# A change to a kernel

A Trainium2 kernel in raw Bass. Each change is traced through the code before it is run; then its result is given, and at the end why.

## The inputs

From the reference program:

~~~python
kernel_name = 'mk_conv_seq_d2_conv_nchw64_r2_2a6a9c'
~~~

The reference program's inputs, by name, type and shape:

~~~text
x: float32 [8, 32, 128, 128]
L0_conv_conv_w: float32 [72, 32]
L0_conv_bn_gamma: float32 [72]
L0_conv_bn_beta: float32 [72]
L0_conv_bn_mean: float32 [72]
L0_conv_bn_var: float32 [72]
L0_conv_lamb_l: float32 [32]
L0_conv_lamb_h: float32 [32]
L0_conv_inside_all: float32 [32, 1, 1]
L1_conv_w1: float32 [32, 32, 20, 20]
~~~

## The kernel

This version passes the check below. Parts that the changes do not touch are left out, as marked.

~~~python
from contextlib import ExitStack
import numpy as np
import concourse.bass as bass
from concourse import mybir
N, C, H = 8, 32, 128
MODES = 20
GROUPS, TAPS = 8, 9
J, Q, S = 4, 3, 2
SQ = S * Q
PLANE = SQ * MODES
HALFP = Q * MODES
HALF = 33
NW = 2 * HALF
NF = MODES + 1
TRIPLES = 12
BPAD = 32
REACH = 4
SLOTS = 12
EDGE = SLOTS - 1
LANES = MODES + 1
MAIN = EDGE * LANES
NTAB = MAIN + 9
FILTERS = GROUPS * TAPS
KROWS = 80
FREQ = ([2, 1, 0, 19, 18, 3, 4, 5, 15, 16, 17], [6, 7, 8, 12, 13, 14, 9, 10, 11, None, None])
FORWARD = ((2, -1), (5, 1), (0, 1), (6, 1))
MIRROR = ((2, 1), (10, -1), (5, -1), (8, -1))
DC_SLOT = 2
O_LT = 0
O_RU = O_LT + 2 * 64
O_BT = O_RU + 4 * 64
O_L = O_BT + N * N
O_EYE = O_L + 6 * 64
O_EX = O_EYE + 4 * C
O_TW = O_EX + J * PLANE
O_LH = O_TW + 2 * NW
O_TURN = O_LH + 3 * H
NC128 = O_TURN + S * Q * C
P_TAB = 0
P_OWN = 4 * NTAB
P_LH = P_OWN + 3 * C
P_BN = P_LH + 3 * C
NPAR = P_BN + 4
def frequency(s, j, q):
    a = min(Q * j + q, MODES // 2)
    return a if s == 0 else (MODES - a) % MODES
def column(s, b):
    return b if s == 0 else (MODES - b) % MODES
def channel_order():
    return np.array([2 * (g * 8 + t * 4 + i) + e for t in range(2) for g in range(2)
                     for e in range(2) for i in range(4)])
def gaussian():
    k = np.exp(-0.5 * np.arange(-REACH, REACH + 1, dtype=np.float32) ** 2)
    return (k / k.sum()).astype(np.float64)
def blur_matrix(n):
    k = gaussian()
    m = np.zeros((n, n))
    for o in range(n):
        for i in range(2 * REACH + 1):
            m[o, min(max(o + i - REACH, 0), n - 1)] += k[i]
    return m
def constants():
# ... lines 63 to 75 left out
    lt = np.tile(lt.reshape(H // 2, 2 * 64), (2, 1))
# ... lines 77 to 85 left out
    ru = np.tile(ru, (2, 1))
# ... lines 87 to 162 left out
    tw = np.tile(tw.reshape(2, 2 * BPAD, NW).transpose(1, 0, 2).reshape(2 * BPAD, 2 * NW), (2, 1))
# ... lines 164 to 178 left out
    for s in range(S):
        for q in range(Q):
            at = O_TURN + (s * Q + (q if s == 0 else Q - 1 - q)) * C
            wide[q * C:(q + 1) * C, at:at + C] = blur_matrix(C).T[:, order]
    narrow = np.zeros((KROWS, P_LH), np.float32)
    narrow[:, P_TAB:P_OWN] = tab.reshape(KROWS, -1)
    group = channel_order() // (C // GROUPS)
    narrow[:FILTERS, P_OWN:P_OWN + C] = (np.arange(FILTERS) // TAPS)[:, None] == group[None]
    narrow[FILTERS, P_OWN + C:P_OWN + 2 * C] = 1
    narrow[FILTERS + 1, P_OWN + 2 * C:P_LH] = -1
    return wide, narrow
def hartley_conv_kernel(nc, x, wide, narrow, conv_wt, mix_w, out):
    fp32 = mybir.dt.float32
    ALU = mybir.AluOpType
    ACT = mybir.ActivationFunctionType
    HC = C // 2
    RING = 3
    EARLY = 5
    NCOL = N + N - EARLY
    PER_BANK = 512 // (2 * J * NCOL)
    weight = blur_matrix(N)
    shared_at = np.cumsum(np.count_nonzero(weight[:, EARLY:], axis=1)).tolist()
    def view(ap, *dims):
        return bass.AP(tensor=ap.tensor, offset=ap.offset, ap=[ap.ap[0], *[list(d) for d in dims]])
    def from_(n, least):
        return not isinstance(n, int) or n >= least
    ctx = ExitStack()
    with ctx:
        def sb(name, shape):
            return ctx.enter_context(nc.sbuf_tensor(name, shape, fp32))
        def sem(name):
            return ctx.enter_context(nc.semaphore(name))
        x_ring = sb("x_ring", [128, RING, HC, 2, H])
        k_wide = sb("k_wide", [128, NC128])
        k_tab = sb("k_tab", [KROWS, NPAR])
        conv_sb = sb("conv_sb", [C, FILTERS])
        w_sb = sb("w_sb", [128, S * Q * MODES, C])
        y_sb = sb("y_sb", [128, 2, 8, 4, 32])
        spec = sb("spec", [128, 3, SLOTS, 32])
        prod = sb("prod", [128, 2, EDGE, LANES])
        edges = sb("edges", [128, 6, 32])
        edges_t = sb("edges_t", [128, 6, C])
        basis = sb("basis", [128, C])
        bn = sb("bn", [KROWS, 6])
        gain = sb("gain", [KROWS, 3, C])
        gmask = sb("gmask", [KROWS, C])
        lf = sb("lf", [96, 1])
        warm = sb("warm", [KROWS, 1])
        kb = sb("kb", [KROWS, C])
        parts = sb("parts", [128, 2, 3, HALFP])
# ... lines 229 to 236 left out
        ps = ctx.enter_context(nc.psum_tensor("ps", [128, 8, 512], fp32))
# ... lines 238 to 241 left out
        idle_ready, cleared = sem("idle_ready"), sem("cleared")
        s1_done, y_out, s2_done, spec_out = map(sem, ("s1_done", "y_out", "s2_done", "spec_out"))
        setup, root_done, logit_done, lf_done, kb_done, coef_done = map(
            sem, ("setup", "root_done", "logit_done", "lf_done", "kb_done", "coef_done"))
        edge_done, edges_out, prod_done, basis_done, basis_out, sums_done, parts_done = map(
            sem, ("edge_done", "edges_out", "prod_done", "basis_done", "basis_out", "sums_done", "parts_done"))
        spread_done, acc_done, placed, placed_act, placed_dve, share_step = map(
            sem, ("spread_done", "acc_done", "placed", "placed_act", "placed_dve", "share_step"))
        zeroed, mixin_dve, mixin_act, mix_done, mixed_act, mixed_dve = map(
            sem, ("zeroed", "mixin_dve", "mixin_act", "mix_done", "mixed_act", "mixed_dve"))
        gaps_zero, turned, modes_out, t_done, cols_act, cols_dve = map(
            sem, ("gaps_zero", "turned", "modes_out", "t_done", "cols_act", "cols_dve"))
        f_done, rows_act, rows_dve = map(sem, ("f_done", "rows_act", "rows_dve"))
        out_done = [sem(f"out_done{i}") for i in range(2)]
        B_Z, B_COEF, B_SMALL = 4, 6, 7
        AT_LOGIT, AT_BASIS, AT_SUM = 0, 16, 64
        B_T, B_F = 3, (5, 6, 7)
        B_TURN, B_MIX = 1, (0, 5, 6, 7)
        def const(offset, *dims):
            return view(k_wide[:, offset:offset + 1], *dims)
        block = ctx.enter_context(nc.Block())
        CHUNKS = [(s, r, 6 if s == 0 else 5) for s in range(3) for r in range(2)]
        PLACED = (1, 1, 2, 2, 3, 3)
        ROUND = 3
        @block.sync
        def _(sp):
            by_pair = x.rearrange("n (i e) (k r) w -> n (e k) i (r w)", e=2, r=2)
            def load(n, g):
                u = n % RING
                if n >= RING:
                    sp.wait_ge(s1_done, 2 * (n - RING) + g + 1)
                sp.dma_start(x_ring[:, u, 8 * g:8 * g + 8, :, :].rearrange("p i r w -> p i (r w)"),
                             by_pair[n, :, 8 * g:8 * g + 8, :]).then_inc(x_in[2 * u + g], 16)
# ... lines 275 to 277 left out
            sp.dma_start(k_tab[:, P_OWN:], narrow[:, P_OWN:]).then_inc(filter_in, 16)
            sp.dma_start(conv_sb[:, :], conv_wt).then_inc(filter_in, 16)
            load(1, 0)
            load(1, 1)
# ... lines 282 to 294 left out
            def store(n, u):
                for s in range(3):
                    sp.wait_ge(rows_act, n * ROUND + PLACED[2 * s])
                    sp.wait_ge(rows_dve, n * ROUND + PLACED[2 * s])
                    pairs = to_pair[bass.ds(n, 1), :, s:HC:3, :].rearrange("a q k e -> q (a k) e")
                    sp.dma_start(pairs, rows[:, u, s:HC:3, :, :].rearrange("q k r w -> q k (r w)")
                                 ).then_inc(out_done[u], 16)
# ... lines 302 to 309 left out
        def _(pe):
            def keep_busy(count):
                for _ in range(count):
                    nc.tensor.matmul(ps[:, 0, 0:256], idle[:, 0:128], idle[:, :], start=True, stop=True)
            def stage1(n, g):
                u = n % RING
                pe.wait_ge(x_in[2 * u + g], 16 * (n // RING + 1))
                if n > 0:
                    pe.wait_ge(y_out, 2 * (n - 1) + g + 1)
                for r in range(2):
                    for e in range(2):
                        rows_in = slice(64 * e, 64 * e + 64)
                        for t in range(2):
                            last = nc.tensor.matmul(ps[64 * t:64 * t + 64, 2 * g + e, :],
                                                    k_wide[rows_in, O_LT + 64 * r:O_LT + 64 * r + 64],
                                                    x_ring[rows_in, u, 8 * g + 4 * t:8 * g + 4 * t + 4, r, :],
                                                    start=(r == 0), stop=(r == 1))
                last.then_inc(s1_done, 1)
            def stage2(n, g):
                if n == 0 and g == 0:
                    pe.wait_ge(turn_in, 16)
                pe.wait_ge(y_out, 2 * n + g + 1)
                if n > 0 and g == 0:
                    pe.wait_ge(spec_out, n)
                for block_w in range(4):
                    for t in range(2):
                        rows_in = slice(64 * t, 64 * t + 64)
                        for half in range(2):
                            last = nc.tensor.matmul(
                                view(ps[64 * half:64 * half + 64, B_Z + t, 8 * g:8 * g + 1], (1, 8), (16, SLOTS)),
                                k_wide[rows_in, O_RU + 64 * block_w:O_RU + 64 * block_w + 64],
                                y_sb[rows_in, g, :, block_w, half * SLOTS:(half + 1) * SLOTS],
                                start=(block_w == 0), stop=(block_w == 3))
                last.then_inc(s2_done, 1)
            def logits(n):
                if n == 0:
                    pe.wait_ge(filter_in, 32)
                pe.wait_ge(spec_out, n + 1)
                if n > 0:
                    pe.wait_ge(parts_done, n if n < N - 2 else (n - 1))
                nc.tensor.matmul(ps[0:FILTERS, B_SMALL, AT_LOGIT:AT_LOGIT + 1], conv_sb[:, :],
                                 spec[0:C, n % 3, DC_SLOT, 0:1], start=True, stop=True).then_inc(logit_done, 1)
            def coefficients(n):
                if n == 0:
                    pe.wait_ge(table_in, 16)
                pe.wait_ge(kb_done, n + 1)
                if n > 0:
                    pe.wait_ge(prod_done, n)
                for quad in range(4):
                    last = nc.tensor.matmul(ps[32 * quad:32 * quad + 32, B_COEF, 0:NTAB], kb[:, :],
                                            k_tab[:, P_TAB + quad * NTAB:P_TAB + (quad + 1) * NTAB],
                                            start=True, stop=True)
                last.then_inc(coef_done, 1)
            def edge_sums(n):
                if n == 0:
                    pe.wait_ge(sums_in, 16)
                pe.wait_ge(edges_out, n + 1)
                if n >= N - 3:
                    pe.wait_ge(lf_done, min(n + 2, N))
                if n > 0:
                    pe.wait_ge(parts_done, n)
                for k in range(3):
                    for side in range(2):
                        i = 3 * side + k
                        last = nc.tensor.matmul(ps[64 * side:64 * side + 64, B_SMALL, AT_BASIS:AT_BASIS + C],
                                                const(O_L + 64 * i, (1, 64)), edges_t[:, i, :],
                                                start=(k == 0), stop=(k == 2))
                last.then_inc(basis_done, 1)
            def mode_sums(n):
                pe.wait_ge(prod_done, n + 1)
                pe.wait_ge(basis_out, n + 1)
                u = n % 2
                def out_at(j, lo, hi):
                    return ps[32 * j:32 * j + 32, B_SMALL, AT_SUM + lo:AT_SUM + hi]
                def plus_minus(half, sign):
                    return const(O_EYE + (half * 2 + sign) * C, (1, C))
                for j in range(J):
                    at, step = FORWARD[j]
                    nc.tensor.matmul(out_at(j, 0, PLANE), plus_minus(j // 2, 0),
                                     view(prod[:, u, at, 0:1], (0, 2), (step * LANES, Q), (1, MODES)),
                                     start=True, stop=False)
                for pl in range(2):
                    for j in range(J):
                        at, step = MIRROR[j]
                        nc.tensor.matmul(out_at(j, pl * HALFP, (pl + 1) * HALFP), plus_minus(j // 2, 1 - pl),
                                         view(prod[:, u, at, MODES:MODES + 1], (step * LANES, Q), (-1, MODES)),
                                         start=False, stop=False)
                for j in range(J):
                    last = nc.tensor.matmul(out_at(j, 0, PLANE), basis[:, :], const(O_EX + j * PLANE, (1, PLANE)),
                                            start=False, stop=True)
                last.then_inc(sums_done, 1)
            pe.wait_ge(idle_ready, 1)
            keep_busy(6)
            pe.wait_ge(tables_in, 16)
            for n in range(N):
                stage1(n, 0)
                if n > 2:
                    edge_sums(n - 3)
                if n > 0:
                    stage2(n - 1, 1)
                if n > 2:
                    mode_sums(n - 3)
                stage1(n, 1)
                if n > 1:
                    logits(n - 2)
                stage2(n, 0)
                if n > 1:
                    coefficients(n - 2)
            logits(N - 2)
            stage2(N - 1, 1)
            edge_sums(N - 3)
            coefficients(N - 2)
            mode_sums(N - 3)
            logits(N - 1)
            edge_sums(N - 2)
            coefficients(N - 1)
            mode_sums(N - 2)
            edge_sums(N - 1)
            mode_sums(N - 1)
            pe.wait_ge(rest_in, 16)
            keep_busy(2)
            for half in weights_in:
                pe.wait_ge(half, 16)
            pe.wait_ge(mixin_dve, 1)
            pe.wait_ge(mixin_act, 1)
            pe.wait_ge(placed, N - EARLY)
            pe.wait_ge(placed_dve, 1)
            pe.wait_ge(placed_act, 1)
            for b in range(MODES):
                at = (b % PER_BANK) * 2 * J * NCOL
                for q in range(Q):
                    for s in range(S):
                        last = nc.tensor.matmul(
                            view(ps[q * C:(q + 1) * C, B_MIX[b // PER_BANK], at:at + 1], (1, 2 * J * NCOL)),
                            w_sb[:, (s * Q + q) * MODES + b, :],
                            mixin[:, q * MODES + b, :, 1 - s:3 - s, :], start=(s == 0), stop=(s == 1))
                if b % PER_BANK == PER_BANK - 1 or b == MODES - 1:
                    last.then_inc(mix_done, 1)
            def turn(n):
                if shared_at[n] > 0:
# ... lines 450 to 452 left out
                for s in range(S):
                    for j in range(J):
                        here = [q for q in range(Q) if (Q * j + q <= MODES // 2 if s == 0
                                                        else 0 < Q * j + q < MODES // 2)]
                        a = Q * j + here[0] if s == 0 else MODES - (Q * j + here[-1])
                        first = here[0] if s == 0 else Q - 1 - here[-1]
                        for quad in range(4):
                            to = (a + quad % 2) * HC
                            at = O_TURN + (s * Q + first) * C + quad // 2 * HC
                            last = nc.tensor.matmul(
                                ps[32 * quad:32 * quad + 32, B_TURN + n % 2, to:to + len(here) * HC],
                                mixed[:, n, s * J + j, :],
                                view(k_wide[0:Q * C, at:at + 1], (C, len(here)), (1, HC)), start=True, stop=True)
                last.then_inc(turned, 1)
            def await_modes(n):
                pe.wait_ge(modes_out, n + 1)
                if from_(n, 1):
                    pe.wait_ge(cols_act, n)
                    pe.wait_ge(cols_dve, n)
            def to_columns(n, u):
                for t in range(TRIPLES // 2):
                    for g in range(2):
                        rows_in = slice(64 * g, 64 * g + 64)
                        for p in range(2):
                            last = nc.tensor.matmul(ps[64 * p:64 * p + 64, B_T + g, t * NW:(t + 1) * NW],
                                                    modes[rows_in, u, 3 * t * NF:3 * t * NF + 64],
                                                    k_wide[rows_in, O_TW + p * NW:O_TW + (p + 1) * NW],
                                                    start=True, stop=True)
                last.then_inc(t_done, 1)
            def to_rows(n, u, part, next_columns=False):
                if part == 0:
                    pe.wait_ge(cols_act, n + 1)
                    pe.wait_ge(cols_dve, n + 1)
                for k in range(3 * part, 3 * part + 3):
                    s, r, nt = CHUNKS[k]
                    if k >= 3:
                        pe.wait_ge(rows_dve if k % 2 == 0 else rows_act, n * ROUND + PLACED[k - 3])
                    elif from_(n, 1):
                        pe.wait_ge(rows_dve if k % 2 == 0 else rows_act, (n - 1) * ROUND + PLACED[k + 3])
                    if k == 2 and next_columns:
                        await_modes(n + 1)
                    for g in range(2):
                        last = nc.tensor.matmul(ps[64 * g:64 * g + 64, B_F[k % 3], 0:nt * NW],
                                                const(O_LH + s * H + r * H // 2, (1, H // 2)),
                                                cols[:, u, 6 * g:6 * g + nt, :], start=True, stop=True)
                    last.then_inc(f_done, 1)
            pe.wait_ge(gaps_zero, 1)
            pe.wait_ge(mixed_dve, 2)
# ... lines 501 to 506 left out
            for n in range(N):
# ... lines 508 to 512 left out
                to_rows(n, n % 2, 1)
        def place_modes(copy, u):
            return copy(view(modes[:, u, 0:1], (NF, HC), (1, NF)), view(ps[:, B_TURN + u, 0:1], (1, HC), (HC, NF)))
        def place_rows(copy, k, u):
            s, r, nt = CHUNKS[k]
            return copy(view(rows[:, u, s, r, 0:1], (3 * 2 * H, nt), (H - HALF, 2), (1, HALF)),
                        view(ps[:, B_F[k % 3], 0:1], (NW, nt), (HALF, 2), (1, HALF)))
        def unmix(copy, bank):
            b0, nb = bank * PER_BANK, min(PER_BANK, MODES - bank * PER_BANK)
            step = 2 * J * NCOL
            copy(view(mixed[:, 0, 0, b0:b0 + 1], (BPAD, J), (S * J * BPAD, NCOL), (1, nb)),
                 view(ps[0:Q * C, B_MIX[bank], 0:1], (2 * NCOL, J), (1, NCOL), (step, nb)))
            skip = 0
            if bank == 0:
                skip = 1
                copy(view(mixed[:, 0, J, 0:1], (BPAD, J), (S * J * BPAD, NCOL)),
                     view(ps[0:Q * C, B_MIX[bank], NCOL:NCOL + 1], (2 * NCOL, J), (1, NCOL)))
            first, at = MODES - b0 - skip, NCOL + skip * step
            return copy(view(mixed[:, 0, J, first:first + 1], (BPAD, J), (S * J * BPAD, NCOL), (-1, nb - skip)),
                        view(ps[0:Q * C, B_MIX[bank], at:at + 1], (2 * NCOL, J), (1, NCOL), (step, nb - skip)))
        def place_sums(j):
            part = slice(C * j, C * j + C)
            return nc.vector.tensor_copy(
                view(mixin[part, 0, j, 0, 0:1], (NCOL, 2), (J * 3 * NCOL, Q * MODES), (1, N)),
                view(acc[part, 0, 0:1], (Q * MODES, 2), (1, Q * MODES), (PLANE, N)))
        def place_minus_odd(j):
            part = slice(C * j, C * j + C)
            return nc.scalar.mul(view(mixin[part, 0, j, 2, 0:1], (J * 3 * NCOL, Q * MODES), (1, N)),
                                 view(acc[part, 0, 0:1], (1, Q * MODES), (PLANE, N)), -1.0)
        def place_raw(copy, n, j):
            part, at = slice(C * j, C * j + C), N + n - EARLY
            return copy(view(mixin[part, 0, j, 0, at:at + 1], (NCOL, 3), (J * 3 * NCOL, HALFP)),
                        parts[part, n % 2, :, :])
        @block.scalar
        def _(act):
            act.dma_start(k_wide[:, O_LT:O_RU], wide[:, O_LT:O_RU]).then_inc(tables_in, 16)
            def filters(n):
                act.wait_ge(logit_done, n + 1)
                nc.scalar.activation(lf[0:FILTERS, :], ps[0:FILTERS, B_SMALL, AT_LOGIT:AT_LOGIT + 1], ACT.Tanh,
                                     bias=bn[0:FILTERS, 5:6], scale=bn[0:FILTERS, 4:5]).then_inc(lf_done, 1)
                act.wait_ge(lf_done, n + 1)
                if n > 0:
                    act.wait_ge(coef_done, n)
                nc.scalar.mul(kb[:, :], gmask[:, :], lf[0:KROWS, :]).then_inc(kb_done, 1)
            def keep_basis(n):
                act.wait_ge(basis_done, n + 1)
                if n > 0:
                    act.wait_ge(sums_done, n)
                nc.scalar.copy(basis[:, :], ps[:, B_SMALL, AT_BASIS:AT_BASIS + C]).then_inc(basis_out, 1)
            def keep_parts(n):
                act.wait_ge(sums_done, n + 1)
                if 1 < n:
                    act.wait_ge(acc_done, min(n - 1, EARLY))
                if n - 2 >= EARLY:
                    act.wait_ge(placed, n - 1 - EARLY)
                done = nc.scalar.copy(view(parts[:, n % 2, 0, 0:1], (1, PLANE)),
                                      ps[:, B_SMALL, AT_SUM:AT_SUM + PLANE])
                if n >= EARLY:
                    done = nc.scalar.mul(parts[:, n % 2, 2, :], ps[:, B_SMALL, AT_SUM:AT_SUM + HALFP], -1.0)
                done.then_inc(parts_done, 1)
            act.wait_ge(setup, 1)
            nc.scalar.activation(bn[:, 1:2], bn[:, 0:1], ACT.Sqrt).then_inc(root_done, 1)
            act.wait_ge(root_done, 1)
            nc.scalar.activation(warm[:, :], bn[:, 1:2], ACT.Tanh)
            act.wait_ge(setup, 4)
            for n in range(N - 3):
                if n > 0:
                    keep_basis(n - 1)
                    keep_parts(n - 1)
                filters(n)
            keep_basis(N - 4)
            keep_parts(N - 4)
            filters(N - 3)
            filters(N - 2)
            keep_basis(N - 3)
            act.wait_ge(acc_done, EARLY)
            act.wait_ge(zeroed, 2)
            place_minus_odd(0)
            keep_parts(N - 3)
            filters(N - 1)
            keep_basis(N - 2)
            place_minus_odd(1)
            keep_parts(N - 2)
            keep_basis(N - 1)
            place_minus_odd(2)
            keep_parts(N - 1)
            place_minus_odd(3).then_inc(mixin_act, 1)
            act.wait_ge(parts_done, N)
            place_raw(nc.scalar.copy, N - 1, 0)
            place_raw(nc.scalar.copy, N - 1, 1).then_inc(placed_act, 1)
            for i in range(2):
                act.wait_ge(mix_done, 2 * i + 1)
                unmix(nc.scalar.copy, 2 * i).then_inc(mixed_act, 1)
            def modes_step(n, u):
                act.wait_ge(turned, n + 1)
                if from_(n, 2):
                    act.wait_ge(t_done, n - 1)
                place_modes(nc.scalar.copy, u).then_inc(modes_out, 1)
            def cols_step(n, u):
                act.wait_ge(t_done, n + 1)
                nc.scalar.copy(cols[:, u, 0:6, :], ps[:, B_T, 0:6 * NW]).then_inc(cols_act, 1)
            def rows_step(n, u, it, chunks):
                if from_(it, 1) and chunks[0] < 3:
                    act.wait_ge(out_done[u], it * 48)
                for k in chunks:
                    act.wait_ge(f_done, n * 6 + k + 1)
                    place_rows(nc.scalar.copy, k, u).then_inc(
                        rows_act, 1)
            def write_step(n, u, it):
                rows_step(n, u, it, (0, 2))
                cols_step(n + 1, 1 - u)
                modes_step(n + 2, u)
                rows_step(n, u, it, (4,))
# ... lines 626 to 638 left out
        def _(dve):
            tt = nc.vector.tensor_tensor
            nc.vector.memset(idle[:, :], 0.5).then_inc(idle_ready, 1)
            nc.vector.memset(lf[:, :], 1.0)
            nc.vector.memset(edges[:, :, :], 0.0).then_inc(cleared, 1)
            def turn_rows(n, g):
                dve.wait_ge(s1_done, 2 * n + g + 1)
                if n > 0:
                    dve.wait_ge(s2_done, 2 * (n - 1) + g + 1)
                nc.vector.transpose(view(y_sb[:, g, 0, 0, 0:1], (1, 1024)),
                                    view(ps[:, 2 * g, 0:1], (1, 1024))).then_inc(y_out, 1)
            def turn_columns(n):
                dve.wait_ge(s2_done, 2 * n + 2)
                if n > 2:
                    dve.wait_ge(prod_done, n - 2)
                nc.vector.transpose(view(spec[:, n % 3, 0, 0:1], (1, SLOTS * 32)),
                                    view(ps[:, B_Z, 0:1], (16, SLOTS), (512, 2), (1, 16))).then_inc(spec_out, 1)
            def products(n):
                u, v = n % 2, n % 3
                dve.wait_ge(coef_done, n + 1)
                dve.wait_ge(spec_out, n + 1)
                if n > 0:
                    dve.wait_ge(edges_out, n)
                else:
                    dve.wait_ge(cleared, 1)
                tt(edges[:, 0:3, 0:LANES + 2], view(spec[:, v, EDGE, 0:1], (0, 3), (1, LANES + 2)),
                   view(ps[:, B_COEF, MAIN:MAIN + 1], (1, 3), (0, LANES + 2)), ALU.mult)
                tt(view(edges[:, 3, 0:1], (32, 3), (EDGE, 2), (1, EDGE)),
                   view(spec[:, v, 0, LANES:LANES + 1], (0, 3), (1, 2), (32, EDGE)),
                   view(ps[:, B_COEF, MAIN + 3:MAIN + 4], (1, 3), (3, 2), (0, EDGE)), ALU.mult).then_inc(edge_done, 1)
                dve.wait_ge(edge_done, n + 1)
                if n > 0:
                    dve.wait_ge(basis_done, n)
                nc.vector.transpose(view(edges_t[:, 0, 0:1], (1, 6 * 32)),
                                    view(edges[:, 0, 0:1], (1, 6 * 32))).then_inc(edges_out, 1)
                if n > 1:
                    dve.wait_ge(sums_done, n - 1)
                tt(prod[:, u, :, :], spec[:, v, 0:EDGE, 0:LANES],
                   view(ps[:, B_COEF, 0:1], (LANES, EDGE), (1, LANES)), ALU.mult).then_inc(prod_done, 1)
            turn_rows(0, 0)
            turn_rows(0, 1)
            dve.wait_ge(filter_in, 32)
            def bn_at(i):
                return k_tab[:, P_BN + i:P_BN + i + 1]
            def row_of(i):
                return k_tab[:, P_LH + i * C:P_LH + (i + 1) * C]
            def own(i):
                return k_tab[:, P_OWN + i * C:P_OWN + (i + 1) * C]
            nc.vector.tensor_scalar(bn[:, 0:1], bn_at(3), 1e-5, None, ALU.add).then_inc(setup, 1)
            nc.vector.scalar_tensor_tensor(gain[:, 0, :], row_of(2), 1.0, row_of(0), op0=ALU.add, op1=ALU.mult)
            tt(gain[:, 1, :], row_of(2), row_of(0), ALU.mult)
            nc.vector.scalar_tensor_tensor(gain[:, 2, :], row_of(1), 1.0, own(1), op0=ALU.add,
                                           op1=ALU.mult).then_inc(setup, 1)
            dve.wait_ge(setup, 2)
            tt(gain[:, 0, :], gain[:, 0, :], own(0), ALU.mult)
            tt(gain[:, 1, :], gain[:, 1, :], own(2), ALU.mult)
            dve.wait_ge(root_done, 1)
            nc.vector.reciprocal(bn[:, 2:3], bn[:, 1:2]).then_inc(setup, 1)
            dve.wait_ge(setup, 3)
            tt(bn[:, 3:4], bn[:, 2:3], bn_at(0), ALU.mult)
            tt(gmask[:, :], gain[:, 0, :], gain[:, 1, :], ALU.add).then_inc(cleared, 1)
            dve.wait_ge(cleared, 2)
            tt(gmask[:, :], gmask[:, :], gain[:, 2, :], ALU.add)
            nc.vector.tensor_scalar(bn[:, 4:5], bn[:, 3:4], 1.0 / (H * H), None, ALU.mult)
            tt(bn[:, 0:1], bn[:, 3:4], bn_at(2), ALU.mult).then_inc(cleared, 1)
            dve.wait_ge(cleared, 3)
            tt(bn[:, 5:6], bn_at(1), bn[:, 0:1], ALU.subtract).then_inc(setup, 1)
            for n in range(1, N):
                turn_rows(n, 0)
                turn_columns(n - 1)
                turn_rows(n, 1)
                if n > 1:
                    products(n - 2)
            turn_columns(N - 1)
            products(N - 2)
            dve.wait_ge(acc_done, EARLY)
            dve.wait_ge(zeroed, 2)
            place_sums(0)
            products(N - 1)
            place_sums(1)
            place_sums(2)
            place_sums(3).then_inc(mixin_dve, 1)
            dve.wait_ge(parts_done, N)
            place_raw(nc.vector.tensor_copy, N - 1, 2).then_inc(placed_dve, 1)
            for quad in range(4):
                at = NF - 1 if quad % 2 == 0 else 0
                last = nc.vector.memset(ps[32 * quad:32 * quad + 32, B_TURN:B_TURN + 2, at * HC:at * HC + HC], 0.0)
            last.then_inc(gaps_zero, 1)
            for i in range(2):
                dve.wait_ge(mix_done, 2 * i + 2)
                unmix(nc.vector.tensor_copy, 2 * i + 1).then_inc(mixed_dve, 1)
            dve.wait_ge(mixed_dve, 2)
            dve.wait_ge(mixed_act, 2)
            steps = [0]
            def add_shares(n):
                for k in range(EARLY, N):
                    if weight[n, k]:
                        if steps[0]:
                            dve.wait_ge(share_step, steps[0])
                        steps[0] += 1
                        nc.vector.scalar_tensor_tensor(
                            mixed[:, n, :, 0:MODES], mixed[:, N + k - EARLY, :, 0:MODES], float(weight[n, k]),
                            mixed[:, n, :, 0:MODES], op0=ALU.mult, op1=ALU.add).then_inc(share_step, 1)
            def cols_step(n, u):
                dve.wait_ge(t_done, n + 1)
                nc.vector.tensor_copy(cols[:, u, 6:TRIPLES, :],
                                      ps[:, B_T + 1, 0:(TRIPLES - 6) * NW]).then_inc(cols_dve, 1)
            def rows_step(n, u, it, chunks):
                if from_(it, 1) and chunks[0] < 3:
                    dve.wait_ge(out_done[u], it * 48)
                for k in chunks:
                    dve.wait_ge(f_done, n * 6 + k + 1)
                    place_rows(nc.vector.tensor_copy, k, u).then_inc(
                        rows_dve, 1)
            add_shares(0)
# ... lines 754 to 756 left out
            for n in range(N):
# ... lines 758 to 762 left out
                rows_step(n, n % 2, n // 2, (3, 5))
        @block.gpsimd
        def _(pool):
            tt = nc.gpsimd.tensor_tensor
            nc.gpsimd.memset(mixin[:, :, :, :, :], 0.0)
            nc.gpsimd.memset(mixed[:, :, :, :], 0.0).then_inc(zeroed, 1)
            nc.gpsimd.memset(modes[:, :, :], 0.0)
            nc.gpsimd.memset(rows[:, :, :, :, :], 0.0).then_inc(zeroed, 1)
            pool.wait_ge(sums_in, 16)
            def spread_step(n):
                pool.wait_ge(parts_done, n + 1)
                lo = max(n - REACH, 0)
                src = view(parts[:, n % 2, 0, 0:1], (0, N - lo), (1, PLANE))
                weight = const(O_BT + n * N + lo, (1, N - lo), (0, PLANE))
                if n == 0:
                    tt(acc[:, :, :], src, weight, ALU.mult).then_inc(acc_done, 1)
                    return
                pool.wait_ge(acc_done, n)
                tt(spread[:, lo:, :], src, weight, ALU.mult).then_inc(spread_done, 1)
                pool.wait_ge(spread_done, n)
                tt(acc[:, lo:, :], acc[:, lo:, :], spread[:, lo:, :], ALU.add).then_inc(acc_done, 1)
            for n in range(EARLY):
                spread_step(n)
            pool.wait_ge(zeroed, 2)
            for n in range(EARLY, N):
                pool.wait_ge(parts_done, n + 1)
                for j in (range(J) if n < N - 1 else (J - 1,)):
                    last = place_raw(nc.gpsimd.tensor_copy, n, j)
                last.then_inc(placed, 1)
def kernel(**inputs):
    import concourse.bacc as bacc
    from concourse.bass_utils import run_bass_kernel_spmd
    wide, narrow = constants()
    order = channel_order()
    w1 = np.asarray(inputs["L1_conv_w1"])[order]
    a_at = np.array([[[frequency(s, j, q) for q in range(Q)] for s in range(S)] for j in range(J)])
    b_at = np.array([[column(s, b) for b in range(MODES)] for s in range(S)])
    mix_w = w1[:, :, a_at[:, :, :, None], b_at[None, :, None, :]]
    mix_w = mix_w.transpose(2, 0, 3, 4, 5, 1).reshape(J * C, S * Q * MODES, C)
    mix_w = np.ascontiguousarray(mix_w)
    def per_channel(a):
        return np.broadcast_to(np.asarray(a).reshape(C)[order], (KROWS, C))
    def per_filter(a):
        a = np.asarray(a).reshape(FILTERS, 1)
        return np.concatenate([a, a[:KROWS - FILTERS]], 0)
    narrow = np.concatenate(
        [narrow] + [per_channel(inputs[f"L0_conv_{k}"]) for k in ("lamb_l", "lamb_h", "inside_all")]
        + [per_filter(inputs[f"L0_conv_bn_{k}"]) for k in ("gamma", "beta", "mean", "var")], 1)
    arrays = {
        "x": np.ascontiguousarray(inputs["x"]),
        "wide": wide,
        "narrow": np.ascontiguousarray(narrow, dtype=np.float32),
        "conv_wt": np.ascontiguousarray(np.asarray(inputs["L0_conv_conv_w"]).T[order]),
        "mix_w": mix_w,
    }
    nc = bacc.Bacc("TRN2", target_bir_lowering=False, num_devices=1)
    args = [nc.dram_tensor(k, a.shape, mybir.dt.from_np(a.dtype), kind="ExternalInput").ap()
            for k, a in arrays.items()]
    out = nc.dram_tensor("out", (N, C, H, H), mybir.dt.float32, kind="ExternalOutput").ap()
    hartley_conv_kernel(nc, *args, out)
    result = run_bass_kernel_spmd(nc, [arrays], core_ids=[0])
    return result.results[0]["out"]
~~~

## The check

Each version is built for the chip and then run in the instruction-level simulator with its race detector on. The run must end, and the outputs must be finite and agree with the reference within bounds. A version can fail by a data race, a semaphore race, a deadlock, NaN or inf, wrong values, a read of memory that it has not written, or a refusal by the build. The simulator fills memory that was never written with NaN and refuses most reads of bytes that still belong to an earlier tile.

## Change 1, to the kernel above

~~~diff
--- before.py
+++ after.py
@@ -193,7 +193,7 @@
     ACT = mybir.ActivationFunctionType
     HC = C // 2
     RING = 3
-    EARLY = 5
+    EARLY = 4
     NCOL = N + N - EARLY
     PER_BANK = 512 // (2 * J * NCOL)
     weight = blur_matrix(N)
@@ -255,6 +255,8 @@
         out_done = [sem(f"out_done{i}") for i in range(2)]
         B_Z, B_COEF, B_SMALL = 4, 6, 7
         AT_LOGIT, AT_BASIS, AT_SUM = 0, 16, 64
+        SMALL = [B_SMALL] * (N - 3) + [0, B_SMALL, 2]
+        COEF = [B_COEF] * (N - 2) + [1, B_COEF]
         B_T, B_F = 3, (5, 6, 7)
         B_TURN, B_MIX = 1, (0, 5, 6, 7)
         def const(offset, *dims):
@@ -345,18 +347,28 @@
                 if n == 0:
                     pe.wait_ge(filter_in, 32)
                 pe.wait_ge(spec_out, n + 1)
-                if n > 0:
-                    pe.wait_ge(parts_done, n if n < N - 2 else (n - 1))
-                nc.tensor.matmul(ps[0:FILTERS, B_SMALL, AT_LOGIT:AT_LOGIT + 1], conv_sb[:, :],
+                if n == N - 3:
+                    pe.wait_ge(y_out, 2 * N - 1)
+                elif n == N - 2:
+                    pe.wait_ge(parts_done, N - 3)
+                elif n == N - 1:
+                    pe.wait_ge(y_out, 2 * N)
+                elif n > 0:
+                    pe.wait_ge(parts_done, n)
+                nc.tensor.matmul(ps[0:FILTERS, SMALL[n], AT_LOGIT:AT_LOGIT + 1], conv_sb[:, :],
                                  spec[0:C, n % 3, DC_SLOT, 0:1], start=True, stop=True).then_inc(logit_done, 1)
             def coefficients(n):
                 if n == 0:
                     pe.wait_ge(table_in, 16)
                 pe.wait_ge(kb_done, n + 1)
-                if n > 0:
+                if n == N - 2:
+                    pe.wait_ge(y_out, 2 * N - 1)
+                elif n == N - 1:
+                    pe.wait_ge(prod_done, N - 2)
+                elif n > 0:
                     pe.wait_ge(prod_done, n)
                 for quad in range(4):
-                    last = nc.tensor.matmul(ps[32 * quad:32 * quad + 32, B_COEF, 0:NTAB], kb[:, :],
+                    last = nc.tensor.matmul(ps[32 * quad:32 * quad + 32, COEF[n], 0:NTAB], kb[:, :],
                                             k_tab[:, P_TAB + quad * NTAB:P_TAB + (quad + 1) * NTAB],
                                             start=True, stop=True)
                 last.then_inc(coef_done, 1)
@@ -364,14 +376,12 @@
                 if n == 0:
                     pe.wait_ge(sums_in, 16)
                 pe.wait_ge(edges_out, n + 1)
-                if n >= N - 3:
-                    pe.wait_ge(lf_done, min(n + 2, N))
-                if n > 0:
+                if 0 < n < N - 3:
                     pe.wait_ge(parts_done, n)
                 for k in range(3):
                     for side in range(2):
                         i = 3 * side + k
-                        last = nc.tensor.matmul(ps[64 * side:64 * side + 64, B_SMALL, AT_BASIS:AT_BASIS + C],
+                        last = nc.tensor.matmul(ps[64 * side:64 * side + 64, SMALL[n], AT_BASIS:AT_BASIS + C],
                                                 const(O_L + 64 * i, (1, 64)), edges_t[:, i, :],
                                                 start=(k == 0), stop=(k == 2))
                 last.then_inc(basis_done, 1)
@@ -380,7 +390,7 @@
                 pe.wait_ge(basis_out, n + 1)
                 u = n % 2
                 def out_at(j, lo, hi):
-                    return ps[32 * j:32 * j + 32, B_SMALL, AT_SUM + lo:AT_SUM + hi]
+                    return ps[32 * j:32 * j + 32, SMALL[n], AT_SUM + lo:AT_SUM + hi]
                 def plus_minus(half, sign):
                     return const(O_EYE + (half * 2 + sign) * C, (1, C))
                 for j in range(J):
@@ -409,30 +419,37 @@
                     stage2(n - 1, 1)
                 if n > 2:
                     mode_sums(n - 3)
+                if n == N - 1:
+                    break
                 stage1(n, 1)
                 if n > 1:
                     logits(n - 2)
                 stage2(n, 0)
                 if n > 1:
                     coefficients(n - 2)
+            logits(N - 3)
+            stage1(N - 1, 1)
             logits(N - 2)
+            coefficients(N - 3)
+            stage2(N - 1, 0)
             stage2(N - 1, 1)
+            coefficients(N - 2)
             edge_sums(N - 3)
-            coefficients(N - 2)
+            logits(N - 1)
             mode_sums(N - 3)
-            logits(N - 1)
+            coefficients(N - 1)
             edge_sums(N - 2)
-            coefficients(N - 1)
             mode_sums(N - 2)
             edge_sums(N - 1)
             mode_sums(N - 1)
             pe.wait_ge(rest_in, 16)
+            pe.wait_ge(parts_done, N - 2)
             keep_busy(2)
             for half in weights_in:
                 pe.wait_ge(half, 16)
             pe.wait_ge(mixin_dve, 1)
             pe.wait_ge(mixin_act, 1)
-            pe.wait_ge(placed, N - EARLY)
+            pe.wait_ge(placed, N - 1 - EARLY)
             pe.wait_ge(placed_dve, 1)
             pe.wait_ge(placed_act, 1)
             for b in range(MODES):
@@ -530,9 +547,9 @@
             first, at = MODES - b0 - skip, NCOL + skip * step
             return copy(view(mixed[:, 0, J, first:first + 1], (BPAD, J), (S * J * BPAD, NCOL), (-1, nb - skip)),
                         view(ps[0:Q * C, B_MIX[bank], at:at + 1], (2 * NCOL, J), (1, NCOL), (step, nb - skip)))
-        def place_sums(j):
+        def place_sums(copy, j):
             part = slice(C * j, C * j + C)
-            return nc.vector.tensor_copy(
+            return copy(
                 view(mixin[part, 0, j, 0, 0:1], (NCOL, 2), (J * 3 * NCOL, Q * MODES), (1, N)),
                 view(acc[part, 0, 0:1], (Q * MODES, 2), (1, Q * MODES), (PLANE, N)))
         def place_minus_odd(j):
@@ -548,7 +565,7 @@
             act.dma_start(k_wide[:, O_LT:O_RU], wide[:, O_LT:O_RU]).then_inc(tables_in, 16)
             def filters(n):
                 act.wait_ge(logit_done, n + 1)
-                nc.scalar.activation(lf[0:FILTERS, :], ps[0:FILTERS, B_SMALL, AT_LOGIT:AT_LOGIT + 1], ACT.Tanh,
+                nc.scalar.activation(lf[0:FILTERS, :], ps[0:FILTERS, SMALL[n], AT_LOGIT:AT_LOGIT + 1], ACT.Tanh,
                                      bias=bn[0:FILTERS, 5:6], scale=bn[0:FILTERS, 4:5]).then_inc(lf_done, 1)
                 act.wait_ge(lf_done, n + 1)
                 if n > 0:
@@ -558,7 +575,7 @@
                 act.wait_ge(basis_done, n + 1)
                 if n > 0:
                     act.wait_ge(sums_done, n)
-                nc.scalar.copy(basis[:, :], ps[:, B_SMALL, AT_BASIS:AT_BASIS + C]).then_inc(basis_out, 1)
+                nc.scalar.copy(basis[:, :], ps[:, SMALL[n], AT_BASIS:AT_BASIS + C]).then_inc(basis_out, 1)
             def keep_parts(n):
                 act.wait_ge(sums_done, n + 1)
                 if 1 < n:
@@ -566,9 +583,9 @@
                 if n - 2 >= EARLY:
                     act.wait_ge(placed, n - 1 - EARLY)
                 done = nc.scalar.copy(view(parts[:, n % 2, 0, 0:1], (1, PLANE)),
-                                      ps[:, B_SMALL, AT_SUM:AT_SUM + PLANE])
+                                      ps[:, SMALL[n], AT_SUM:AT_SUM + PLANE])
                 if n >= EARLY:
-                    done = nc.scalar.mul(parts[:, n % 2, 2, :], ps[:, B_SMALL, AT_SUM:AT_SUM + HALFP], -1.0)
+                    done = nc.scalar.mul(parts[:, n % 2, 2, :], ps[:, SMALL[n], AT_SUM:AT_SUM + HALFP], -1.0)
                 done.then_inc(parts_done, 1)
             act.wait_ge(setup, 1)
             nc.scalar.activation(bn[:, 1:2], bn[:, 0:1], ACT.Sqrt).then_inc(root_done, 1)
@@ -580,23 +597,23 @@
                     keep_basis(n - 1)
                     keep_parts(n - 1)
                 filters(n)
-            keep_basis(N - 4)
-            keep_parts(N - 4)
-            filters(N - 3)
-            filters(N - 2)
-            keep_basis(N - 3)
             act.wait_ge(acc_done, EARLY)
             act.wait_ge(zeroed, 2)
             place_minus_odd(0)
+            keep_basis(N - 4)
+            place_minus_odd(1)
+            keep_parts(N - 4)
+            filters(N - 3)
+            place_minus_odd(2)
+            filters(N - 2)
+            place_minus_odd(3).then_inc(mixin_act, 1)
+            keep_basis(N - 3)
+            filters(N - 1)
             keep_parts(N - 3)
-            filters(N - 1)
             keep_basis(N - 2)
-            place_minus_odd(1)
             keep_parts(N - 2)
             keep_basis(N - 1)
-            place_minus_odd(2)
             keep_parts(N - 1)
-            place_minus_odd(3).then_inc(mixin_act, 1)
             act.wait_ge(parts_done, N)
             place_raw(nc.scalar.copy, N - 1, 0)
             place_raw(nc.scalar.copy, N - 1, 1).then_inc(placed_act, 1)
@@ -662,10 +679,10 @@
                 else:
                     dve.wait_ge(cleared, 1)
                 tt(edges[:, 0:3, 0:LANES + 2], view(spec[:, v, EDGE, 0:1], (0, 3), (1, LANES + 2)),
-                   view(ps[:, B_COEF, MAIN:MAIN + 1], (1, 3), (0, LANES + 2)), ALU.mult)
+                   view(ps[:, COEF[n], MAIN:MAIN + 1], (1, 3), (0, LANES + 2)), ALU.mult)
                 tt(view(edges[:, 3, 0:1], (32, 3), (EDGE, 2), (1, EDGE)),
                    view(spec[:, v, 0, LANES:LANES + 1], (0, 3), (1, 2), (32, EDGE)),
-                   view(ps[:, B_COEF, MAIN + 3:MAIN + 4], (1, 3), (3, 2), (0, EDGE)), ALU.mult).then_inc(edge_done, 1)
+                   view(ps[:, COEF[n], MAIN + 3:MAIN + 4], (1, 3), (3, 2), (0, EDGE)), ALU.mult).then_inc(edge_done, 1)
                 dve.wait_ge(edge_done, n + 1)
                 if n > 0:
                     dve.wait_ge(basis_done, n)
@@ -674,7 +691,7 @@
                 if n > 1:
                     dve.wait_ge(sums_done, n - 1)
                 tt(prod[:, u, :, :], spec[:, v, 0:EDGE, 0:LANES],
-                   view(ps[:, B_COEF, 0:1], (LANES, EDGE), (1, LANES)), ALU.mult).then_inc(prod_done, 1)
+                   view(ps[:, COEF[n], 0:1], (LANES, EDGE), (1, LANES)), ALU.mult).then_inc(prod_done, 1)
             turn_rows(0, 0)
             turn_rows(0, 1)
             dve.wait_ge(filter_in, 32)
@@ -706,20 +723,23 @@
             for n in range(1, N):
                 turn_rows(n, 0)
                 turn_columns(n - 1)
+                if n == N - 1:
+                    dve.wait_ge(acc_done, EARLY)
+                    dve.wait_ge(zeroed, 2)
+                    place_sums(nc.vector.tensor_copy, 0)
+                    place_sums(nc.vector.tensor_copy, 1).then_inc(mixin_dve, 1)
                 turn_rows(n, 1)
                 if n > 1:
                     products(n - 2)
             turn_columns(N - 1)
             products(N - 2)
-            dve.wait_ge(acc_done, EARLY)
-            dve.wait_ge(zeroed, 2)
-            place_sums(0)
             products(N - 1)
-            place_sums(1)
-            place_sums(2)
-            place_sums(3).then_inc(mixin_dve, 1)
+            dve.wait_ge(parts_done, N - 1)
+            place_raw(nc.vector.tensor_copy, N - 2, 0)
+            place_raw(nc.vector.tensor_copy, N - 2, 1)
             dve.wait_ge(parts_done, N)
-            place_raw(nc.vector.tensor_copy, N - 1, 2).then_inc(placed_dve, 1)
+            place_raw(nc.vector.tensor_copy, N - 1, 2)
+            place_raw(nc.vector.tensor_copy, N - 1, 3).then_inc(placed_dve, 1)
             for quad in range(4):
                 at = NF - 1 if quad % 2 == 0 else 0
                 last = nc.vector.memset(ps[32 * quad:32 * quad + 32, B_TURN:B_TURN + 2, at * HC:at * HC + HC], 0.0)
@@ -784,11 +804,15 @@
             for n in range(EARLY):
                 spread_step(n)
             pool.wait_ge(zeroed, 2)
-            for n in range(EARLY, N):
+            pool.wait_ge(acc_done, EARLY)
+            place_sums(nc.gpsimd.tensor_copy, 2)
+            for n in range(EARLY, N - 1):
                 pool.wait_ge(parts_done, n + 1)
-                for j in (range(J) if n < N - 1 else (J - 1,)):
+                for j in (range(J) if n < N - 2 else range(2, J)):
                     last = place_raw(nc.gpsimd.tensor_copy, n, j)
                 last.then_inc(placed, 1)
+                if n == EARLY:
+                    place_sums(nc.gpsimd.tensor_copy, 3)
 def kernel(**inputs):
     import concourse.bacc as bacc
     from concourse.bass_utils import run_bass_kernel_spmd
~~~

### Trace

1. Hunks in order.
- `EARLY = 4`: NCOL 11→12, shared_at, shapes of mixin and mixed.
- `SMALL` = banks 7,7,7,7,7,0,7,2 for n=0..7. `COEF` = banks 6 six times, then 1, 6.
- logits, coefficients, edge_sums, mode_sums: banks by n, new waits on y_out, parts_done and prod_done; the lf_done wait goes.
- PE order: the n=7 trip breaks after mode_sums(4) and a new tail follows. keep_busy waits parts_done 6, and the placed wait becomes 3.
- place_sums takes `copy`.
- ACT: filters, keep_basis and keep_parts use SMALL; place_minus_odd moves earlier.
- DVE: products uses COEF; place_sums 0,1 move before turn_rows(7,1); place_raw(6,0), (6,1), (7,2), (7,3).
- Pool: place_sums 2,3; place_raw for n=4,5 on all j, n=6 on j=2,3.

2. Shapes. PER_BANK = 512//(2·4·12) = 5, so 20 columns still fill the four B_MIX banks. The last start is 4·96 = 384, ending at 480 ≤ 512. Raw columns are N+n-EARLY = 8..11 < 12. The allocations of mixin and mixed are left out. By their strides, growth is 60·4·3·4 = 2880 bytes and 8·32·4 = 1024 bytes. The total comes to about 190 KiB against 208 usable, so it fits.

3. Does spreading only n=0..3 lose anything? spread_step(0..3) gives acc_done 4. `add_shares` covers k=4..7. Now weight[0,4] is nonzero, so shared_at[0]=1, and add_shares(0) issues one share after both mixed waits. turn(0) enters `if shared_at[n] > 0:`; its body is left out and not guessed. The share count follows the same matrix, so the printed numbers agree.

4. Parts ring. keep_parts(4) waits acc_done 3 (slot 0, n=2). keep_parts(5) waits acc_done 4 (n=3). keep_parts(6) waits placed 1, and the sole reader of n=4 is Pool's all-j place_raw. keep_parts(7) waits placed 2 for n=5. The split n=6 is never overwritten. The minus plane is written for n≥4, just where place_raw reads it.

5. Bank 0 for n=5. stage1(7,0) writes banks 0,1 and turn_rows(7,0) reads them, giving y_out 15. logits(5) waits `y_out, 2 * N - 1` = 15. filters(5) reads bank 0. Could edge_sums(5), now without parts_done or lf_done, collide with it? It waits edges_out 6, which needs coef_done 6, which needs kb_done 6, after filters(5). mode_sums(5) waits basis_out 6, after keep_basis(5). keep_busy writes bank 0 after `parts_done, N - 2` = 6, after keep_parts(5). Each conflict is ordered.

6. Bank 7 for n=6. logits(6) waits parts_done 5, after keep_parts(4). The removed lf_done wait kept edge_sums off filters(6)'s bank. Now edge_sums(5) is in bank 0, and edge_sums(6) waits edges_out 7, behind coef_done 7 and kb_done 7, so filters(6) has finished. mode_sums(6) waits basis_out 7.

7. Bank 2 for n=7. stage1(7,1) writes banks 2,3; turn_rows(7,1) gives y_out 16; logits(7) waits 16. edge_sums(7) waits edges_out 8, behind filters(7). The DVE gap memset of banks 1,2 follows `parts_done, N` = 8, so keep_basis(7) and keep_parts(7) have read bank 2.

8. COEF. coefficients(6) writes bank 1 after y_out 15. Its reader products(6) precedes the gap memset on DVE. coefficients(7) writes bank 6 after prod_done 6, so products(5) has read it. kb is guarded by `coef_done, n` in filters. For n=5 the branch gives prod_done 5, as needed.

9. has_written. The Trainium skill states that a first matmul clears bits across its bank and quadrants. Each edge_sums and mode_sums call finishes its accumulation before PE issues the next group, so no open sum loses bits. In stage2 the g=0 group ends before g=1 starts.

10. Deadlock in the tail. ACT waits acc_done 4 before keep_basis(4); that needs keep_parts(3), already run in its n=4 trip. PE logits(5) needs y_out 15: turn_rows(7,0) needs s1_done 15 and s2_done 13, both issued. DVE place_sums waits acc_done 4, reachable. stage1(7,1) issues. logits(6) needs spec_out 7 (s2_done 14, issued) and parts_done 5. coefficients(5) needs filters(5), right after keep_parts(4).

11. Then stage2(7,0) needs spec_out 7; stage2(7,1) needs y_out 16, which comes before products(5) on DVE. coefficients(6) needs filters(6), whose coef_done 6 is issued. edge_sums(5) needs edges_out 6 from products(5). logits(7) needs turn_columns(7), after products(5), whose sums_done 4 is long met. Is filters(7), ahead of keep_parts(5), a cycle? It needs logit_done 8 and coef_done 7, neither of which needs parts_done 6. mode_sums(5) needs basis_out 6, and keep_basis(5) comes before filters(7). coefficients(7) needs kb_done 8. products(6) needs basis_done 6 and sums_done 5; products(7) needs basis_done 7 and sums_done 6. All precede their consumers.

12. ACT tail: keep_basis(6) needs edge_sums(6), after coefficients(7), which filters(7) already released. keep_parts(6) and (7) need placed 1 and 2, produced from parts_done 5 and 6. PE waits placed 3, exactly the number of Pool trips n=4,5,6.

13. SBUF reuse. turn_columns(7) writes spec slot 1 after prod_done 5, so products(4) and, through coef_done 5, logits(4) are over. products(7) overwrites prod slot 1 after sums_done 6. basis waits sums_done n. edges_t waits basis_done n.

14. mixin coverage. Sums: DVE 0,1, Pool 2,3; minus: ACT 0..3. Raw n=4,5: Pool all j; n=6: DVE 0,1 and Pool 2,3; n=7: ACT 0,1 and DVE 2,3. All are disjoint and follow `zeroed` 2 and, for sums, acc_done 4. Pool's copies touch SBUF only, legal for it. place_sums(3) sits before the n=5 increment, so placed 3 covers it: the Pool completion rule joins all cores and each core takes its instructions in order. placed_dve and placed_act sit on the last copies of in-order engines.

15. Mix banks. Bank 5 was last read by turn_columns(7), covered by spec_out 8 in logits(7). Bank 6 was last read by products(7), covered by placed_dve. Bank 7 was last read by keep_parts(6), covered by placed_act. Bank 0 is covered in step 5. Later banks 3,4 had their last readers before logits(7).

16. Weighing: no fault found. The riskiest new access is edge_sums(n≥5) with its waits removed; `pe.wait_ge(edges_out, n + 1)` closes it through coef_done and kb_done. Left-out lines (allocations, turn's wait) carry the remaining doubt. The forecast is that the version passes.

Verdict before the run: it passes the check (chance of passing: 88 in 100).

### Result

The version failed with a data race.

~~~text
RaceCondition: Single-core race (core 0)
WRITE(lf) without proper synchronization with prior op READ(lf) which is Activation instruction #28, but this WRITE is only synchronized with Activation instructions through #27.
Prior Instruction I-1745 : ACT Activation wait:S[coef_done]>=5 out=[dt.float32@kb_set:[[32, 80], [1, 32]]] in=[dt.float32@gmask_set:[[32, 80], [1, 32]], 0, dt.float32@lf_set:[[1, 80], [1, 1]], 0] func=ActivationFunctionType.Identity  update:S[kb_done]++1
Current Instruction I-1748 : ACT Activation wait:S[logit_done]>=7 out=[dt.float32@lf_set:[[1, 72], [1, 1]]] in=[dt.float32@ps_set+3584:[[4096, 72], [1, 1]], dt.float32@bn_set+5:[[6, 72], [1, 1]], dt.float32@bn_set+4:[[6, 72], [1, 1]], 0] func=ActivationFunctionType.Tanh  update:S[lf_done]++1
~~~

## Trying a fix

The prior instruction, waiting for `coef_done` 5, is the `kb` multiply of `filters(5)`, which reads `lf`. The current one, waiting for `logit_done` 7, is the Tanh of `filters(6)`, which overwrites `lf` without having waited for that read. Before the change PE ran `coefficients(N - 3)`, with its wait for `kb_done` 6, ahead of `logits(N - 2)`, so `logit_done` 7 carried the ordering. The new tail issues `logits(N - 2)` before `coefficients(N - 3)`, and the chain is gone. Engine order alone does not supply it. For n = 7 the chain still exists through `coefficients(N - 2)`. A wait for `kb_done` n before the Tanh closes every trip at the place of reuse and keeps the new PE order, which moving `coefficients(N - 3)` back would undo.

~~~diff
--- before.py
+++ after.py
@@ -566,4 +566,6 @@
             def filters(n):
                 act.wait_ge(logit_done, n + 1)
+                if n > 0:
+                    act.wait_ge(kb_done, n)
                 nc.scalar.activation(lf[0:FILTERS, :], ps[0:FILTERS, SMALL[n], AT_LOGIT:AT_LOGIT + 1], ACT.Tanh,
                                      bias=bn[0:FILTERS, 5:6], scale=bn[0:FILTERS, 4:5]).then_inc(lf_done, 1)
~~~

`kb_done` n counts the multiply of `filters(n - 1)`, so its read of `lf` ends before the next Tanh writes. The increment comes from an earlier ACT instruction whose own waits are already met, so no cycle arises, and later increments follow the wait on ACT. No space or count changes. The remaining risk is a second fault hidden behind this one: the moved banks recount as ordered, but the left-out waits of `turn` rest on `shared_at[0]` becoming 1. A pass is likely. Chance of passing: 87 in 100.

The patched version passed the check.

The pass confirms that ordering the Tanh after the preceding read of `lf` removes the race; it was not run on a chip. The patch cures the reported fault and keeps the new PE order. For n other than 6 the wait repeats an order already present. A `kb_done` wait in `logits(N - 2)` would also serve. The body of the `if` in `turn` is not printed, so the forecast's "left-out waits of `turn`" is a guess about its content.

## Why change 1 failed

The deciding rule is the race detector's, as the message shows it: a write on ACT needs order, from a wait or an explicit drain, after an earlier ACT read of the same bytes. Before the change PE's wait inside `coefficients` lent that order to the single buffer `lf`.

Chip harm is unclear: the Trainium skill calls ACT strict FIFO, yet says consecutive ACTIVATEs overlap by about 93 ns; the stale cases that it measures between two instructions of one engine are reads after writes, and here `place_minus_odd(2)` stands between.

The trace in hindsight. No step visited the reuse of `lf`. Step 8 closed `kb` with "guarded by `coef_done, n` in filters" and did not ask what orders the next Tanh after the multiply that reads `lf`. Step 10 listed the needs of `logits(6)` as `spec_out` 7 and `parts_done` 5, ahead of `coefficients(5)`, but used them only to rule out deadlock. The reordering of PE calls was thus checked for liveness, for bank order and for the buffers that steps 4, 8 and 13 name, not for the waits it displaced, and step 16 concluded wrongly that there was no fault.

Two smaller slips: step 1 says the placed wait "becomes 3", but N - EARLY was already 3 with EARLY 5. Step 2 gives a total of about 190 KiB although several allocations are not printed, so only the two growth figures, 2880 and 1024 bytes, are supported.

To carry over. When calls are reordered on one engine, list every wait that the moved-back call carried for those now ahead of it, and recheck the buffers on other engines that relied on that wait, including an engine's own write after its own read.
